# A change to a kernel

A Trainium2 kernel in raw Bass. Each change is traced through the code before it is run; then its result is given, and at the end why.

## The inputs

The reference program's inputs, by name, type and shape:

~~~text
x: float32 [6250, 128]
src: int32 [100000]
dst: int32 [100000]
edge_type_4: int32 [100000]
edge_type_64: int32 [100000]
edge_weight1: float32 [100000, 1]
L0_gnn_W1: float32 [4, 256, 128]
L0_gnn_b1: float32 [4, 128]
L0_gnn_W2: float32 [4, 128, 128]
L0_gnn_b2: float32 [4, 128]
L0_gnn_attn_w: float32 [4, 256]
L0_gnn_attn_b: float32 [4]
L0_gnn_w_ih: float32 [384, 128]
L0_gnn_w_hh: float32 [384, 128]
L0_gnn_b_ih: float32 [384]
L0_gnn_b_hh: float32 [384]
L0_gnn_ln_gamma: float32 [128]
L0_gnn_ln_beta: float32 [128]
L1_gnn_high_atts: float32 [1, 128]
L1_gnn_diff_atts: float32 [1, 128]
L2_gnn_weight: float32 [8, 128, 128]
L2_gnn_w_comp: float32 [64, 8]
L2_gnn_h_bias: float32 [128]
L2_gnn_loop_weight: float32 [128, 128]
L3_gnn_W1: float32 [128, 128]
L3_gnn_b1: float32 [128]
L3_gnn_W2: float32 [128, 128]
L3_gnn_b2: float32 [128]
L3_gnn_W3: float32 [128, 128]
L3_gnn_b3: float32 [128]
~~~

## The kernel

This version passes the check below. Parts that the changes do not touch are left out, as marked.

~~~python
import numpy as np
import concourse.bass as bass
from concourse import mybir
from contextlib import ExitStack
F32 = mybir.dt.float32
BF16 = mybir.dt.bfloat16
I32 = mybir.dt.int32
ALU = mybir.AluOpType
ACT = mybir.ActivationFunctionType
AX = mybir.AxisListType.X
ds = bass.ds
P = 128
N, E, H = 6250, 100000, 128
TYPES, RELS, BASES = 4, 64, 8
# ... lines 15 to 17 left out
NW = -(-N // P) + 1
NP = NW * P
LASTW, LASTN = N // P, N % P
EC = -(-E // P)
# ... lines 22 to 28 left out
GROUPS = TILES // G
TP = TILES + STEP
SLOTS = P * TILES
BUCKETS = TYPES * NW
REAL = TYPES * (NW - 1)
CHUNK = REAL // 2
VG = -(-(TILES + (TYPES - 1) * (NW - 1)) // G)
VT = VG * G
COLS = 4
KG = -(-EC // COLS)
BATCH = 4
PF, SF = 6, 2
F_SRC, F_SRCT, F_KEYB, F_KEY, F_REL, F_WEIGHT = range(6)
SW = H + 2
# ... lines 43 to 48 stand in the diff
def bcast_last(ap, n):
    return ap.unsqueeze(2).to_broadcast([ap.shape[0], ap.shape[1], n])
class Scope:
    def __init__(self, nc, name):
        self.nc, self.name, self.ctx, self.work, self.sems = nc, name, ExitStack(), ExitStack(), []
# ... lines 54 to 65 left out
    def sb(self, name, shape, dt=F32):
        return self.ctx.enter_context(self.nc.sbuf_tensor(f"{self.name}_{name}", shape, dt))
    def ps(self, name, shape, dt=F32):
        return self.ctx.enter_context(self.nc.psum_tensor(f"{self.name}_{name}", shape, dt))
    def sem(self, name):
        self.sems.append(self.ctx.enter_context(self.nc.semaphore(f"{self.name}_{name}")))
        return self.sems[-1]
    def block(self):
        return self.work.enter_context(self.nc.Block())
def chained(engine, semaphore):
    count = [0]
    def link(instruction):
        count[0] += 1
        instruction.then_inc(semaphore, 1)
        engine.wait_ge(semaphore, count[0])
    return link
def wait(engine, semaphore, value):
    if not isinstance(value, int) or value > 0:
        engine.wait_ge(semaphore, value)
def for_windows(engine, body):
    for z in range(2):
        body(z, z, True)
    with engine.Fori(1, NW // 2) as i:
        for z in range(2):
            body(2 * i + z, z, False)
def for_groups(engine, stages, ring=R, groups=GROUPS):
# ... lines 92 to 111 left out
def gather_groups(pool, ring, freed, gathered, parts):
    for g in range(GROUPS):
        slot = g % ring
        wait(pool, freed, g - ring + 1)
# ... lines 116 to 120 left out
def flat(ap):
    return ap.rearrange("p a f -> p (a f)")
def bring_windows(pool, q, parts):
    def bring(w, z, first):
        wait(pool, q["turned"], w - 1)
        pool.sem_inc(q["turns"], 1)
        for whole, staged in parts:
            last = pool.tensor_copy(staged[:, z, :], flat(whole[:, ds(w, 1), :]))
        last.then_inc(q["brought"], 1)
    for_windows(pool, bring)
def for_steps(engine, stages):
    for_groups(engine, stages, 2, NW)
def norm_vector(v, link, q, X, Y, tmp, st, n, relu=True):
    link(v.tensor_reduce(st[:, 0, :], X[:, :, :], AX, ALU.add))
    link(v.tensor_scalar(st[:, 0, :], st[:, 0, :], 1.0 / H, None, ALU.mult))
    v.tensor_tensor(Y[:, :, :], X[:, :, :], bcast_last(st[:, 0, :], H), ALU.subtract).then_inc(q["centred"], 1)
    v.wait_ge(q["squared"], 2 * n + 1)
    link(v.tensor_reduce(st[:, 1, :], tmp[:, :, :], AX, ALU.add))
    v.tensor_scalar(st[:, 1, :], st[:, 1, :], 1.0 / H, EPS, ALU.mult, ALU.add).then_inc(q["centred"], 1)
# ... lines 140 to 148 left out
    act.activation(st[:, 2, :], st[:, 1, :], ACT.Sqrt).then_inc(q["squared"], 1)
def load_nodes(sp, X, x, loaded):
# ... lines 151 to 241 stand in the diff
        taken = [0]
        def view(n):
            taken[0] += n
            assert taken[0] <= (BUCKETS + 1) * SW
            return flat_region[:, taken[0] - n:taken[0]]
        src, dst, typ, rel = (view(EC).bitcast(I32) for _ in range(4))
        weight, bucket_d, slot_d = view(EC), view(EC), view(EC)
# ... lines 249 to 254 left out
        counted = view(2 * VT + 2 * GROUPS)
        total, first, u1, tb, c3 = (view(BUCKETS) for _ in range(5))
# ... lines 257 to 265 left out
        def after_norm(n):
            late[0] += n
# ... lines 268 to 281 stand in the diff
        spare_d, spare = s.sb("spare_d", [P, SPARE]), s.sb("spare", [P, SPARE])
        rowi, tilei = s.sb("rowi", [P, COLS * BATCH], I32), s.sb("tilei", [P, COLS * BATCH], I32)
        rowf, tilef = s.sb("rowf", [P, COLS * BATCH]), s.sb("tilef", [P, COLS * BATCH])
        cols = s.sb("cols", [P, 8])
        nti, nt, end, off = s.sb("nti", [P, NW], I32), s.sb("nt", [P, NW]), s.sb("end", [P, NW]), s.sb("off", [P, NW])
# ... lines 287 to 308 stand in the diff
            engine.dma_start(t[P - 1:P, 0:LAST_EC], a[(P - 1) * EC:E].rearrange("(p c) -> p c", p=1)).then_inc(semaphore, 16)
        @block.sync
        def _(sp):
# ... lines 312 to 321 left out
            sp.wait_ge(q["w_cleared"], 1)
            for t in range(TYPES):
                sp.dma_start(wa[:, t, 0:H], A["L0_gnn_W1"][t, 0:H, :]).then_inc(q["w_loaded"], 16)
# ... lines 325 to 332 stand in the diff
            for z in range(2):
                sp.wait_ge(stored_a[z], 16 * (NW // 2))
            for z in range(2):
                sp.wait_ge(K["scattered"][z], 16 * (EC // 2))
            sp.dma_start(K["slots"][:, :, :], D["slots_d"][0:SLOTS, :].rearrange("(p t) f -> p t f", t=TILES)).then_inc(q["slots_in"], 16)
            sp.wait_ge(q["slots_in"], 16)
        @block.gpsimd
        def _(pool):
            link = chained(pool, q["pool"])
            pool.iota(K["iota"][:, :], [[1, K["iota"].shape[1]]], base=0, channel_multiplier=0,
                      allow_small_or_imprecise_dtypes=True).then_inc(q["iota"], 1)
            pool.iota(K["pid"][:, :], [[0, 1]], base=0, channel_multiplier=1,
                      allow_small_or_imprecise_dtypes=True).then_inc(q["iota"], 1)
# ... lines 346 to 350 left out
            pool.iota(spare[:, :], [[P, SPARE]], base=SLOTS + P - 1, channel_multiplier=0,
                      allow_small_or_imprecise_dtypes=True).then_inc(q["iota"], 1)
            pool.iota(c3, [[TYPES - 1, NW], [1, TYPES]], base=1, channel_multiplier=0,
                      allow_small_or_imprecise_dtypes=True).then_inc(q["iota"], 1)
# ... lines 355 to 360 stand in the diff
                if c % (COLS * BATCH) == 0:
                    pool.wait_ge(q["rows_d"], c // (COLS * BATCH) + 1)
# ... lines 363 to 365 left out
        def _(act):
# ... lines 367 to 374 left out
            act.activation(payd[:, :, F_KEY], keyi, ACT.Copy).then_inc(q["paid"], 1)
            act.activation(pays[:, :, 0].bitcast(I32), dst, ACT.Copy)
            act.wait_ge(q["keys"], 2)
            act.activation(pays[:, :, 1], keyi_s, ACT.Copy).then_inc(q["paid_s"], 1)
# ... lines 379 to 396 stand in the diff
            for t, value in ((src, NP), (dst, NP), (typ, 0), (rel, 0)):
                v.memset(t[:, LAST_EC:EC], value)
            link(v.memset(weight[:, LAST_EC:EC], 0.0))
            v.nop().then_inc(q["cleared"], 1)
            v.memset(X[:, LASTW:NW, :], 0.0).then_inc(q["x_cleared"], 1)
            v.memset(K["ones"][:, :], 1.0)
# ... lines 403 to 424 stand in the diff
            link(v.tensor_scalar(nti[:, :], ntd, float(P - 1), None, ALU.add))
            link(v.tensor_scalar(nti[:, :], nti[:, :], 7, None, ALU.logical_shift_right))
            link(v.tensor_scalar(ntd, nti[:, :], 1.0, None, ALU.max))
            link(v.tensor_tensor_scan(endd, ntd, K["ones"][:, 0:NW], 0.0, ALU.add, ALU.mult))
            link(v.tensor_tensor(offd, endd, ntd, ALU.subtract))
            starts = first.rearrange("p (w t) -> p w t", t=TYPES)
# ... lines 431 to 437 stand in the diff
            link(v.tensor_scalar(spare_d[:, :], wini[:, LAST_EC:EC], float(NW), None, ALU.is_equal))
            link(v.tensor_tensor(spare_d[:, :], spare_d[:, :], spare[:, :], ALU.mult))
            def rows_of(slot, row, done):
                def rows(c0, c1):
                    n = c1 - c0
                    at = slot[:, c0:c1]
# ... lines 444 to 448 left out
                    link(v.tensor_scalar(rowi[:, 0:n], rowi[:, 0:n], P - 1, None, ALU.bitwise_and))
                    v.tensor_copy(tilef[:, 0:n], tilei[:, 0:n])
# ... lines 451 to 457 stand in the diff
            link(v.tensor_scalar(tb, inti[:, 0:BUCKETS], -1.0, None, ALU.add))
            tiles_of = tb.rearrange("p (w t) -> p w t", t=TYPES)
# ... lines 460 to 463 left out
            v.nop().then_inc(q["ends"], 1)
            v.wait_ge(q["cols"], 1)
            v.wait_ge(D_.used, 2 * KG)
# ... lines 467 to 471 left out
            v.tensor_scalar(passed_w[:, :], tcol[0:NW, 0:TP], cols[0:NW, 4:5], None, ALU.is_ge).then_inc(q["passed"], 1)
# ... lines 473 to 499 left out
            v.nop().then_inc(q["tabled"], 1)
            v.tensor_scalar(wini, src, 7, None, ALU.logical_shift_right)
            link(v.tensor_scalar(keyi_s, src, P - 1, None, ALU.bitwise_and))
            v.nop().then_inc(q["keys"], 1)
# ... lines 504 to 506 left out
            v.memset(wb[:, :, :], 0.0)
            v.memset(bias[:, :, :], 0.0).then_inc(q["w_cleared"], 1)
# ... lines 509 to 529 stand in the diff
            n = K["iota"].shape[1]
            for first_t in range(0, TP, n):
                width = min(n, TP - first_t)
                o = v.tensor_scalar(tcol_s[:, first_t:first_t + width], K["iota"][0:NW, 0:width], float(first_t), None, ALU.add)
            link(o)
            v.tensor_scalar(passed_s, tcol_s, cols[0:NW, 4:5], None, ALU.is_ge).then_inc(q["passed"], 1)
            v.wait_ge(q["table"], 2)
            for h in range(2):
# ... lines 538 to 545 stand in the diff
                    pe.matmul(bank[0:CHUNK, 4, 2 * n + c:2 * n + c + 1], row[0:1, c * CHUNK:(c + 1) * CHUNK], K["ones"][0:1, 0:1], start=True, stop=True)
            pe.matmul(bank[0:NW, 4, 4:5], endd[0:1, :], K["ones"][0:1, 0:1], start=True, stop=True).then_inc(q["cols"], 1)
            pe.wait_ge(q["passed"], 1)
            for h in range(2):
                pe.matmul(bank[0:1, 6 + h, 0:TP // 2], K["ones"][0:NW, 0:1], passed_w[:, h * (TP // 2):(h + 1) * (TP // 2)], start=True, stop=True)
                for c in range(2):
                    pe.matmul(bank[:, h, 0:VT // 2], K["ones"][0:CHUNK, :], passed_u[:, c, h * (VT // 2):(h + 1) * (VT // 2)], start=(c == 0), stop=(c == 1))
# ... lines 553 to 564 stand in the diff
                    m = pe.matmul(pa[:, c, 0:half], hT[:, z, :], wa[:, 2 * c:2 * c + 2, :].rearrange("p a c -> p (a c)"), start=True, stop=True)
# ... lines 566 to 579 stand in the diff
            for h in range(2):
                m = pe.matmul(bank[0:1, 6 + h, 0:TP // 2], K["ones"][0:NW, 0:1], passed_s[:, h * (TP // 2):(h + 1) * (TP // 2)], start=True, stop=True)
            m.then_inc(q["table"], 1)
def load_windows_of(nc, K, side, g, before=0):
    if isinstance(g, int):
        first = max(G * g - before, 0)
        at = slice(first, G * (g + 1))
    else:
        at = ds(g * G - before, G + before)
    _, windows = nc.values_load_multi_w_load_instructions(
        K["tile_win"][0:1, side, at], engines=[mybir.EngineType.DVE], min_val=0, max_val=NW - 1,
        skip_runtime_bounds_check_because="the chip clamps the windows to NW - 1 as it works them out")
    return [windows[0]] * (G + before - len(windows)) + list(windows)
def edges0(nc, A, D, K, region):
    with Scope(nc, "edge0") as s:
        place = K["x"][:, :, :].rearrange("p w h -> p (w h)")
        used = [0]
        def view(n):
            used[0] += n
            return place[:, used[0] - n:used[0]]
        rows = view(R0 * G * SW).rearrange("p (r c) -> p r c", c=SW)
# ... lines 601 to 603 left out
        hot = s.sb("hot", [P, 4, G, P])
# ... lines 605 to 607 left out
        q = {n: s.sem(n) for n in ("counted", "hot", "turned", "copied", "summed", "scored", "hidden", "product", "added",
# ... lines 609 to 611 left out
        slots, regs = K["slots"], K["regs"]
# ... lines 613 to 620 left out
        def _(sp):
            def tile_in(g, slot, turn):
                sp.wait_ge(gathered[slot], 16 * G * (turn + 1))
                sp.sem_inc(q["tiles_in"], 1)
            def tile_out(g, slot, turn):
                at = slice(g, g + 1) if isinstance(g, int) else ds(g, 1)
# ... lines 627 to 638 left out
        def _(v):
            v.memset(hidden[:, :, :, H + 1:H + 2], 1.0).then_inc(q["counted"], 1)
            tile_and_bucket = {}
            def hots(g, slot):
                words = tile_and_bucket[g] = load_registers(mybir.EngineType.DVE, REG_DVE, G * g, G, TILES * 256 - 1)
                wait(v, q["product"], g - 3)
                for j in range(G):
                    tile = (words[j] >> 8).with_bounds(min_val=0, max_val=TILES - 1)
                    o = v.tensor_scalar(hot[:, slot, j, :], K["iota"][:, 0:P], slots[:, ds(tile, 1), F_KEYB],
                                        K["negoff"][:, G * g + j:G * g + j + 1], ALU.subtract, ALU.is_equal)
                o.then_inc(q["hot"], 1)
            def accumulate(g, slot):
                words = tile_and_bucket.pop(g)
                v.wait_ge(q["product"], g + 1)
                for j in range(G):
                    at = flat(sums[:, ds((words[j] & 255).with_bounds(min_val=0, max_val=BUCKETS - 1), 1), :])
# ... lines 655 to 709 left out
    hid, X = K["h"], K["x"]
# ... lines 711 to 714 left out
        pieces = s.sb("pieces", [RELS, BASES, 3], BF16)
# ... lines 716 to 719 left out
        place = X[:, :, :].rearrange("p w h -> p (w h)")
        used = [0]
        def view(n, z=1, parts=P):
            used[0] += n
            assert used[0] <= NW * H
            at = place[0:parts, used[0] - n:used[0]]
            return at.rearrange("p (z c) -> p z c", z=z) if z > 1 else at
# ... lines 727 to 731 left out
        hT = view(2 * MANY, 2)
        cT, aT = view(MANY, parts=TYPES), view(MANY)
        r = view(MANY)
        z_, arg, new, out = (s.sb(n, [P, MANY]) for n in ("update", "arg", "new", "out"))
# ... lines 736 to 739 left out
        rows = flat_region[:, NW * H:NW * (H + HW)].rearrange("p (w c) -> p w c", w=NW)
# ... lines 741 to 751 left out
        slots = K["slots"]
# ... lines 753 to 812 left out
            def turn(b, u):
                wait(pe, q["odd_out" if u % 2 else "even_out"], 3 * b + u // 2)
                for n, w in enumerate(windows(b)):
                    if u < TYPES:
                        m = pe.transpose(p_t[:, u % 2, n * P:(n + 1) * P], acc[:, w, u, 0:H], K["ident"][:, :])
                    elif u == TYPES:
                        m = pe.transpose(p_t[:, u % 2, n * P:(n + 1) * P], hid[:, w, :], K["ident"][:, :])
                    else:
                        m = pe.transpose(p_t[0:TYPES, u % 2, n * P:(n + 1) * P], acc[:, w, :, H], K["ident"][:, :])
                m.then_inc(q["turned"], 1)
# ... lines 823 to 923 left out
                v.tensor_scalar(relhot[:, slot, :, :], p_r[:, slot, :].rearrange("p (g n) -> p g n", g=G), K["pid"][0:RELS, 0:1], None,
                                ALU.is_equal).then_inc(q["relhot_done"], 1)
# ... lines 926 to 1000 left out
        slots = s.sb("slots", [P, TP, SF])
        rows = s.sb("rows", [P, R1, G, HW])
# ... lines 1003 to 1010 left out
        row = s.sb("row", [1, 2, TP])
# ... lines 1012 to 1076 left out
                v.tensor_tensor(other[:, slot % 2, :, :], bcast_mid(K["iota"][:, 0:P], G),
                                bcast_last(slots[:, ds(g * G, G), 1], P), ALU.not_equal).then_inc(q["other_done"], 1)
# ... lines 1079 to 1135 left out
            def products(g, slot, turn):
                z = slot % 2
                pe.wait_ge(q["prob_done"], g + 1)
                wait(pe, q["scaled_done"], g - 1)
                for j in range(G):
                    m = pe.matmul(p_u[:, z, j // 2, (j % 2) * HW:(j % 2) * HW + H + 1], prob[:, z, j, :], rows[:, slot, j, 0:H + 1], start=True, stop=True)
                m.then_inc(q["sums"], 1)
            for_groups(pe, [(1, turn_scores), (3, products), (2, turn_weights)], R1)
def finish1(nc, A, D, K, acc):
    X, hid = K["x"], K["h"]
# ... lines 1146 to 1165 left out
def tables2(nc, A, D, K, acc):
    hid = K["h"]
    C = BASES * H
# ... lines 1169 to 1171 left out
        bias = s.sb("bias", [1, H])
        hs, hT = s.sb("hs", [P, 2, H]), s.sb("hT", [P, 2, P])
# ... lines 1174 to 1201 left out
            def turn(w, z, _):
                wait(pe, q["copied"], w - 1)
                pe.wait_ge(q["brought"], w + 1)
                pe.transpose(p_t[:, z, 0:P], hs[:, z, :], K["ident"][:, :]).then_inc(q["turned"], 1)
            def products(w, z, _):
                pe.wait_ge(q["copied"], w + 1)
                wait(pe, q["out_a"], w - 1)
                wait(pe, q["out_b"], 2 * (w - 1))
                for c in range(2):
                    pe.matmul(p_z[:, z, c, :], hT[:, z, :], wt[:, 4 * c:4 * c + 4, :].rearrange("p b h -> p (b h)"), start=True, stop=True)
                pe.matmul(p_l[:, z, 0:H], hT[:, z, :], wl[:, :], start=True, stop=False)
                pe.matmul(p_l[:, z, 0:H], K["ones"][0:1, :], bias[:, :], start=False, stop=True).then_inc(q["product"], 1)
# ... lines 1214 to 1216 left out
            def turned(w, z, _):
                act.wait_ge(q["turned"], w + 1)
                wait(act, q["product"], w - 1)
                act.activation(hT[:, z, :], p_t[:, z, 0:P], ACT.Copy).then_inc(q["copied"], 1)
# ... lines 1221 to 1235 left out
def edges2(nc, D, K, acc):
    C = BASES * H
# ... lines 1238 to 1241 left out
        rows = s.sb("rows", [P, R, G, C])
# ... lines 1243 to 1248 left out
        slots = K["slots"]
# ... lines 1250 to 1269 left out
            def hots(g, slot):
                wait(v, q["product"], g - 1)
                v.tensor_tensor(onehot[:, slot % 2, :, :], bcast_mid(K["iota"][:, 0:P], G),
                                bcast_last(slots[:, ds(g * G, G), F_KEY], P), ALU.is_equal).then_inc(q["onehot_done"], 1)
# ... lines 1274 to 1309 left out
            def products(g, slot, turn):
                z = slot % 2
                pe.wait_ge(q["onehot_done"], g + 1)
                pe.wait_ge(q["scaled"], g + 1)
                pe.wait_ge(q["chain"], LINKS * (g + 1))
                wait(pe, q["added"], G * (g - 1))
                for j in range(G):
                    at = p_m[:, z, j * P:(j + 1) * P]
                    for n, b in enumerate(PARTS):
                        m = pe.matmul(at, onehot[:, z, j, :], rows[:, slot, j, b * H:(b + 1) * H], start=(n == 0), stop=(n == len(PARTS) - 1))
                m.then_inc(q["product"], 1)
            for_groups(pe, [(0, products)])
def finish2(nc, A, D, K, acc):
    X, hid = K["x"], K["h"]
# ... lines 1324 to 1337 left out
    hid = K["h"]
    with Scope(nc, f"tab3_{layer}") as s:
        wt = s.sb("wt", [P, H])
        hs, hT = s.sb("hs", [P, 2, H]), s.sb("hT", [P, 2, P])
# ... lines 1342 to 1361 left out
            def turn(w, z, _):
                wait(pe, q["copied"], w - 1)
                pe.wait_ge(q["brought"], w + 1)
                pe.transpose(p_t[:, z, 0:P], hs[:, z, :], K["ident"][:, :]).then_inc(q["turned"], 1)
            def products(w, z, _):
                pe.wait_ge(q["copied"], w + 1)
                wait(pe, q["out"], w - 1)
                pe.matmul(p_y[:, z, 0:H], hT[:, z, :], wt[:, :], start=True, stop=True).then_inc(q["product"], 1)
# ... lines 1370 to 1385 left out
        rows = s.sb("rows", [P, R3, G, H])
        onehot = s.sb("onehot", [P, 2, G, P])
        psum = s.ps("psum", [P, 2, 512])
# ... lines 1389 to 1391 left out
        slots = K["slots"]
# ... lines 1393 to 1399 left out
            def hots(g, slot, turn):
                wait(v, q["product"], g - 1)
                v.tensor_tensor(onehot[:, slot % 2, :, :], bcast_mid(K["iota"][:, 0:P], G),
                                bcast_last(slots[:, ds(g * G, G), F_KEY], P), ALU.is_equal).then_inc(q["onehot_done"], 1)
# ... lines 1404 to 1413 left out
            def products(g, slot, turn):
                pe.wait_ge(q["onehot_done"], g + 1)
                pe.wait_ge(gathered[slot], 16 * G * (turn + 1))
                wait(pe, q["added"], G * (g - 1))
                for j in range(G):
                    m = pe.matmul(psum[:, slot % 2, j * P:(j + 1) * P], onehot[:, slot % 2, j, :], rows[:, slot, j, :], start=True, stop=True)
                m.then_inc(q["product"], 1)
            for_groups(pe, [(0, products)], R3)
def finish3(nc, A, out, K, layer, acc, own):
    X, hid = K["x"], K["h"]
    last = layer == 3
    with Scope(nc, f"fin3_{layer}") as s:
        bias = s.sb("bias", [P, H])
# ... lines 1427 to 1449 left out
def build(nc, A, out, stop=99):
# ... lines 1451 to 1460 left out
        K = {
            "iota": s.sb("iota", [P, BUCKETS]), "pid": s.sb("pid", [P, 1]), "ones": s.sb("ones", [P, P]), "ident": s.sb("ident", [P, P]),
            "iota_b": s.sb("iota_b", [P, BUCKETS], BF16),
            "ident_b": s.sb("ident_b", [P, P], BF16),
            "regs": s.sb("regs", [P, VG * (2 * G + 1)], I32),
            "dis": s.sb("dis", [P, NW]),
# ... lines 1467 to 1471 left out
        K["slots"] = s.sb("slots", [P, TILES, PF])
# ... lines 1473 to 1507 left out
    A = {n: nc.dram_tensor(f"in_{n}", a.shape, mybir.dt.from_np(a.dtype), kind="ExternalInput").ap() for n, a in laid.items()}
# ... lines 1509 to 1512 left out
~~~

## The check

Each version is built for the chip and then run in the instruction-level simulator with its race detector on. The run must end, and the outputs must be finite and agree with the reference within bounds. A version can fail by a data race, a semaphore race, a deadlock, NaN or inf, wrong values, a read of memory that it has not written, or a refusal by the build. The simulator fills memory that was never written with NaN and refuses most reads of bytes that still belong to an earlier tile.

## Change 1, to the kernel above

~~~diff
--- before.py
+++ after.py
@@ -43,6 +43,10 @@
 HW = H + 4
 LAG0 = 3
 MANY = 4 * P
+QH, QB = KG // 2, 28
+QR = 3 * QB
+BLOCKS = KG // QB
+assert QH * 2 == KG and BLOCKS * QB == KG and QR <= P and QH <= P
 REG_DVE, REG_PE, REG_SP = 32, 64, 96
 def bcast_mid(ap, n):
     return ap.unsqueeze(1).to_broadcast([ap.shape[0], n, ap.shape[1]])
@@ -151,91 +155,97 @@
     sp.dma_start(X[:, 0:LASTW, :], x[0:LASTW * P, :].rearrange("(w p) h -> p w h", p=P)).then_inc(loaded, 16)
     sp.dma_start(X[0:LASTN, LASTW, :], x[LASTW * P:N, :]).then_inc(loaded, 16)
 class Ranking:
-    def __init__(self, s, K, name, n, ring, bucket, slot, psum, total, moves, place):
+    def __init__(self, s, K, name, n, ring, bucket, slot, psum, count_bank, total, base_banks, together, place):
         self.K, self.n, self.ring, self.bucket, self.slot, self.psum = K, n, ring, bucket, slot, psum
-        self.total, self.moves = total, moves
+        self.count_bank, self.total, self.base_banks, self.together = count_bank, total, base_banks, together
         self.per = 512 // n if n > 128 else COLS
-        self.next, self.part = place(n).bitcast(I32), place(n).bitcast(I32)
-        self.pieces = place(n).bitcast(BF16).rearrange("p (z n) -> p z n", z=2)
-        self.hot, self.used, self.summed, self.moved, self.based, self.ranked, self.picked = (
-            s.sem(f"{name}_{x}") for x in ("hot", "used", "summed", "moved", "based", "ranked", "picked"))
+        self.counts = place(2 * n)[0:QH, :].rearrange("p (h n) -> p h n", h=2)
+        self.whole = place(n)[0:QR, :].bitcast(I32)
+        self.pieces = place(BLOCKS * n // 2)[0:QR, :].bitcast(BF16).rearrange("p (b n) -> p b n", b=BLOCKS)
+        self.own = place(2 * COLS * n).rearrange("p (z c) -> p z c", z=2) if together else None
+        self.hot, self.used, self.counted, self.totalled, self.firsts, self.based, self.pieced, self.ranked, self.owned, self.picked = (
+            s.sem(f"{name}_{x}") for x in ("hot", "used", "counted", "totalled", "firsts", "based", "pieced", "ranked", "owned", "picked"))
     def columns(self, k):
         return range(COLS * k, min(COLS * (k + 1), EC))
     def hot_of(self, i, j, count=1):
         return self.ring[:, i % 4, j * self.n:(j + count) * self.n]
     def hots(self, v, i):
         wait(v, self.used, i - 3)
-        wait(v, self.picked, i - KG - 3)
-        for j, c in enumerate(self.columns(i % KG)):
-            o = v.tensor_scalar(self.hot_of(i, j), self.K["iota_b"][:, 0:self.n], self.bucket[:, c:c + 1], None, ALU.is_equal)
-        o.then_inc(self.hot, 1)
-    def count_hots(self, v):
-        for k in range(KG):
-            self.hots(v, k)
+        wait(v, self.owned if self.together else self.picked, i - KG - 3)
+        columns = self.columns(i % KG)
+        if self.together:
+            c0, n = columns[0], len(columns)
+            v.tensor_tensor(self.hot_of(i, 0, n).rearrange("p (c b) -> p c b", b=self.n), bcast_mid(self.K["iota"][:, 0:self.n], n),
+                            bcast_last(self.bucket[:, c0:c0 + n], self.n), ALU.is_equal).then_inc(self.hot, 1)
+        else:
+            for j, c in enumerate(columns):
+                o = v.tensor_scalar(self.hot_of(i, j), self.K["iota_b"][:, 0:self.n], self.bucket[:, c:c + 1], None, ALU.is_equal)
+            o.then_inc(self.hot, 1)
+    def count(self, pe, k):
+        pe.wait_ge(self.hot, k + 1)
+        h, q, n = k // QH, k % QH, len(self.columns(k))
+        row = self.K["slide"][:, QH - 1 - q:2 * QH - 1 - q]
+        for j in range(n):
+            m = pe.matmul(self.count_bank[0:QH, h * self.n:(h + 1) * self.n], row, self.hot_of(k, j),
+                          start=(q == 0 and j == 0), stop=(q == QH - 1 and j == n - 1))
+        m.then_inc(self.used, 1)
+    def take_counts(self, v):
         v.wait_ge(self.used, KG)
-    def count(self, pe):
-        for k in range(KG):
-            pe.wait_ge(self.hot, k + 1)
-            n = len(self.columns(k))
-            for j in range(n):
-                m = pe.matmul(self.total, self.K["ones_b"][:, :], self.hot_of(k, j), start=(k == 0 and j == 0), stop=(k == KG - 1 and j == n - 1))
-            m.then_inc(self.used, 1)
-    def rank(self, pe):
-        def group_sum(k):
-            pe.wait_ge(self.hot, KG + k + 1)
-            wait(pe, self.moved, k - 1)
-            n = len(self.columns(k))
-            for j in range(n):
-                m = pe.matmul(self.moves[k % 2], self.K["ones_b"][:, :], self.hot_of(KG + k, j), start=(j == 0), stop=(j == n - 1))
-            m.then_inc(self.summed, 1)
-        def slots(k):
-            pe.wait_ge(self.based, k + 1)
-            wait(pe, self.picked, k - 1)
-            n = len(self.columns(k))
-            for first in range(0, n, self.per):
-                count = min(self.per, n - first)
-                bank = self.psum[k % 2][first // self.per][:, 0:count * self.n]
-                def columns_from(j):
-                    return bank[:, (j - first) * self.n:].rearrange("p (c b) -> p c b", b=self.n)
-                pe.matmul(columns_from(first), self.K["ones_b"][:, :], bcast_mid(self.pieces[:, k % 2, :], count), start=True, stop=False)
-                for j in range(first + count - 1):
-                    at = max(j + 1, first)
-                    pe.matmul(columns_from(at), self.K["ones_b"][:, :], bcast_mid(self.hot_of(KG + k, j), first + count - at),
-                              start=False, stop=False)
-                m = pe.matmul(bank, self.K["before_b"][:, :], self.hot_of(KG + k, first, count), start=False, stop=True)
-            m.then_inc(self.ranked, 1)
-            pe.nop().then_inc(self.used, 1)
-        group_sum(0)
-        for k in range(KG):
-            if k + 1 < KG:
-                group_sum(k + 1)
-            slots(k)
-    def next_slots(self, v, link, k):
-        if k:
-            v.wait_ge(self.summed, k)
-            link(v.tensor_tensor(self.next[:, :], self.next[:, :], self.moves[(k - 1) % 2], ALU.add))
-            v.nop().then_inc(self.moved, 1)
-        link(v.tensor_tensor(self.part[:, :], self.next[:, :], self.K["masks"][:, 0:1].to_broadcast([P, self.n]), ALU.bitwise_and))
-        wait(v, self.ranked, k - 1)
-        v.tensor_copy(self.pieces[:, k % 2, :], self.part[:, :]).then_inc(self.based, 1)
-    def pick(self, v, link, rows):
-        self.hots(v, KG)
-        self.hots(v, KG + 1)
-        self.next_slots(v, link, 0)
-        for k in range(KG):
-            if k + 2 < KG:
-                self.hots(v, KG + k + 2)
-            if k + 1 < KG:
-                self.next_slots(v, link, k + 1)
-            v.wait_ge(self.ranked, k + 1)
-            for j, c in enumerate(self.columns(k)):
+        v.tensor_copy(self.counts, self.count_bank[0:QH, 0:2 * self.n].rearrange("p (h n) -> p h n", h=2)).then_inc(self.counted, 1)
+    def totals(self, pe):
+        pe.wait_ge(self.counted, 1)
+        for h in range(2):
+            m = pe.matmul(self.total, self.K["ones"][0:QH, :], self.counts[:, h, :], start=(h == 0), stop=(h == 1))
+        m.then_inc(self.totalled, 1)
+    def base(self, pe, b, first):
+        wait(pe, self.pieced, b - 1)
+        at = self.base_banks[b % 2][0:QR, 0:self.n]
+        for h in range(2):
+            pe.matmul(at, self.K["rows_before"][0:QH, 2 * b + h, :], self.counts[:, h, :], start=(h == 0), stop=False)
+        pe.matmul(at, self.K["ones"][0:1, 0:QR], first[0:1, :], start=False, stop=True).then_inc(self.based, 1)
+    def cut(self, v, link, b):
+        v.wait_ge(self.based, b + 1)
+        link(v.tensor_copy(self.whole, self.base_banks[b % 2][0:QR, 0:self.n]))
+        link(v.tensor_tensor(self.whole, self.whole, self.K["masks"][0:QR, 0:1].to_broadcast([QR, self.n]), ALU.bitwise_and))
+        v.tensor_copy(self.pieces[:, b, :], self.whole).then_inc(self.pieced, 1)
+    def slots(self, pe, k):
+        pe.wait_ge(self.hot, KG + k + 1)
+        pe.wait_ge(self.pieced, k // QB + 1)
+        wait(pe, self.owned if self.together else self.picked, k - 1)
+        n = len(self.columns(k))
+        chosen = self.K["choose"][:, k % QB:k % QB + 1].to_broadcast([QR, P])
+        for first in range(0, n, self.per):
+            count = min(self.per, n - first)
+            bank = self.psum[k % 2][first // self.per][:, 0:count * self.n]
+            def columns_from(j):
+                return bank[:, (j - first) * self.n:].rearrange("p (c b) -> p c b", b=self.n)
+            pe.matmul(columns_from(first), chosen, bcast_mid(self.pieces[:, k // QB, :], count), start=True, stop=False)
+            for j in range(first + count - 1):
+                at = max(j + 1, first)
+                pe.matmul(columns_from(at), self.K["ones_b"][:, :], bcast_mid(self.hot_of(KG + k, j), first + count - at),
+                          start=False, stop=False)
+            m = pe.matmul(bank, self.K["before_b"][:, :], self.hot_of(KG + k, first, count), start=False, stop=True)
+        m.then_inc(self.ranked, 1)
+        pe.nop().then_inc(self.used, 1)
+    def pick(self, v, k, rows):
+        v.wait_ge(self.ranked, k + 1)
+        columns = self.columns(k)
+        if self.together:
+            c0, n = columns[0], len(columns)
+            own = self.own[:, k % 2, 0:n * self.n]
+            wait(v, self.picked, k - 1)
+            v.tensor_tensor(own, self.hot_of(KG + k, 0, n), self.psum[k % 2][0][:, 0:n * self.n], ALU.mult).then_inc(self.owned, 1)
+            v.wait_ge(self.owned, k + 1)
+            v.tensor_reduce(self.slot[:, c0:c0 + n], own.rearrange("p (c b) -> p c b", b=self.n), AX, ALU.add).then_inc(self.picked, 1)
+        else:
+            for j, c in enumerate(columns):
                 at = self.psum[k % 2][j // self.per][:, (j % self.per) * self.n:(j % self.per + 1) * self.n]
                 o = v.tensor_tensor_reduce(self.hot_of(KG + k, j), self.hot_of(KG + k, j), at,
                                            1.0, 0.0, ALU.mult, ALU.add, self.slot[:, c:c + 1])
             o.then_inc(self.picked, 1)
-            if k % BATCH == BATCH - 1 or k == KG - 1:
-                v.wait_ge(self.picked, k + 1)
-                rows(COLS * (k // BATCH) * BATCH, min(COLS * (k + 1), EC))
+        if k % BATCH == BATCH - 1 or k == KG - 1:
+            v.wait_ge(self.picked, k + 1)
+            rows(COLS * (k // BATCH) * BATCH, min(COLS * (k + 1), EC))
 def prologue(nc, A, D, K, region):
     with Scope(nc, "pro") as s:
         flat_region = region[:, :, :].rearrange("p b c -> p (b c)")
@@ -268,14 +278,14 @@
             assert late[0] <= NW * H
             return flat_x[:, late[0] - n:late[0]]
         wa, wb = (after_norm(TYPES * SW).rearrange("p (t c) -> p t c", c=SW) for _ in range(2))
-        bias = after_norm(TYPES * SW)[0:1, :].rearrange("p (t c) -> p t c", c=SW)
+        bias = after_norm(TYPES * SW).rearrange("p (t c) -> p t c", c=SW)
         after_norm(2 * TP - 3 * TYPES * SW)
         hot_s = after_norm(4 * COLS * NW // 2).bitcast(BF16).rearrange("p (z c) -> p z c", z=4)
         tcol_s, passed_s = (flat_x[0:NW, n * TP:(n + 1) * TP] for n in range(2))
         assert 2 * TP <= late[0]
         bucket_s, slot_s = after_norm(EC), after_norm(EC)
         oa = after_norm(2 * TYPES * SW).rearrange("p (z c) -> p z c", z=2)
-        hs, hT = (after_norm(2 * P).rearrange("p (z c) -> p z c", z=2) for _ in range(2))
+        hT = after_norm(2 * P).rearrange("p (z c) -> p z c", z=2)
         payd = K["slots"][:, 0:EC, :]
         pays = K["pays"]
         row_d, row_s = s.sb("row_d", [P, EC], I32), K["row_s"]
@@ -287,22 +297,34 @@
         st = s.sb("st", [P, 3, NW])
         masks = s.sb("masks_f", [P, 4])
         K["masks"] = s.sb("masks", [P, 1], I32)
-        K.update({n: s.sb(n, [P, P], BF16) for n in ("ones_b", "before_b", "rest_b")})
+        K.update({n: s.sb(n, [P, P], BF16) for n in ("ones_b", "before_b")})
+        K["slide"], K["choose"] = s.sb("slide", [P, 2 * QH - 1], BF16), s.sb("choose", [QR, QB], BF16)
+        K["rows_before"] = view(2 * BLOCKS * QR)[0:QH, :].rearrange("p (b r) -> p b r", r=QR)
+        group_of = s.sb("group_of", [P, QR])
+        piece = s.sb("piece", [P, 3])
         bank = s.ps("bank", [P, 8, 512])
         names = ("memset", "iota", "made", "cleared", "loaded_d", "loaded_r", "patterned", "zeroed", "keys", "paid", "paid_s", "rows_d", "rows_s",
                  "dve", "pool", "cols", "passed", "table", "tabled", "ends", "x_cleared", "x_loaded", "centred", "squared", "normed",
-                 "w_cleared", "w_loaded", "turned", "copied", "pa_done", "pb_done", "pa_out", "pb_out", "brought", "slots_in")
+                 "w_cleared", "w_loaded", "turned", "copied", "pa_done", "pb_done", "pa_out", "pb_out", "triangles", "slots_in")
         q = {n: s.sem(n) for n in names}
         stored_a = [s.sem(f"stored_a{z}") for z in range(2)]
         D_ = Ranking(s, K, "d", BUCKETS, hot_d, bucket_d, slot_d, [[bank[:, 2 * z + h, :] for h in range(2)] for z in range(2)],
-                     bank[:, 5, 0:BUCKETS], [bank[:, 4 + 2 * z, 0:BUCKETS] for z in range(2)], view)
+                     bank[:, 5, :], bank[:, 4, 0:BUCKETS], [bank[:, 6 + z, :] for z in range(2)], False, view)
+        assert taken[0] <= REAL * SW
         S_ = Ranking(s, K, "s", NW, hot_s, bucket_s, slot_s, [[bank[:, 4 + z, :]] for z in range(2)],
-                     bank[:, 0, 0:NW], [bank[:, 1 + z, 0:NW] for z in range(2)], after_norm)
+                     bank[:, 4, :], bank[:, 5, 0:NW], [bank[:, 4 + z, :] for z in range(2)], True, after_norm)
         X, hid = K["x"], K["h"]
         half = TYPES * SW // 2
         ptr, pa, pb = bank[:, 6:8, :], bank[:, 0:2, :], bank[:, 2:4, :]
         taba = D["tab_src"].rearrange("(w p t) c -> w p (t c)", p=P, t=TYPES)
         block = s.block()
+        def counted_with(w):
+            return range(min(16 * w, KG), min(16 * (w + 1), KG))
+        def ranked_with(w):
+            n = w - COUNTING
+            return range(max(min(6 * n, KG), 0), max(min(6 * (n + 1), KG), 0))
+        COUNTING = -(-KG // 16)
+        assert 6 * (NW - COUNTING) >= KG
         def edge_array(engine, t, a, semaphore):
             for p0, p1 in ((0, 112), (112, P - 1)):
                 engine.dma_start(t[p0:p1, :], a[p0 * EC:p1 * EC].rearrange("(p c) -> p c", c=EC)).then_inc(semaphore, 16)
@@ -325,8 +347,9 @@
                 sp.dma_start(wb[:, t, 0:H], A["L0_gnn_W1"][t, H:2 * H, :]).then_inc(q["w_loaded"], 16)
                 sp.dma_start(wa[:, t, H:H + 1], A["L0_gnn_attn_w"][t, 0:H].rearrange("(p a) -> p a", a=1)).then_inc(q["w_loaded"], 16)
                 sp.dma_start(wb[:, t, H:H + 1], A["L0_gnn_attn_w"][t, H:2 * H].rearrange("(p a) -> p a", a=1)).then_inc(q["w_loaded"], 16)
-            sp.dma_start(bias[0:1, :, 0:H], A["L0_gnn_b1"].rearrange("(a t) h -> a t h", a=1)).then_inc(q["w_loaded"], 16)
-            sp.dma_start(bias[0:1, :, H], A["L0_gnn_attn_b"].rearrange("(a t) -> a t", a=1), allow_slow_non_contiguous=True).then_inc(q["w_loaded"], 16)
+            for t in range(TYPES):
+                sp.dma_start(bias[:, t, 0:H], A["L0_gnn_b1"][t:t + 1, :].to_broadcast([P, H])).then_inc(q["w_loaded"], 16)
+                sp.dma_start(bias[:, t, H:H + 1], A["L0_gnn_attn_b"][t:t + 1].rearrange("(a b) -> a b", a=1).to_broadcast([P, 1])).then_inc(q["w_loaded"], 16)
             for w in range(NW):
                 sp.wait_ge(q["pa_out"], w + 1)
                 sp.dma_start(taba[w, :, :], oa[:, w % 2, :]).then_inc(stored_a[w % 2], 16)
@@ -355,6 +378,14 @@
             pool.iota(tcol, [[1, VT]], base=0, channel_multiplier=0, allow_small_or_imprecise_dtypes=True).then_inc(q["iota"], 1)
             pool.iota(tlast, [[G, GROUPS]], base=G - 1, channel_multiplier=0,
                       allow_small_or_imprecise_dtypes=True).then_inc(q["iota"], 1)
+            pool.iota(group_of[:, :].rearrange("p (a b) -> p a b", a=3), [[0, 3], [1, QB]], base=0, channel_multiplier=0,
+                      allow_small_or_imprecise_dtypes=True).then_inc(q["iota"], 1)
+            pool.wait_ge(q["iota"], 7)
+            for b in range(BLOCKS):
+                for h in range(2):
+                    o = pool.tensor_scalar(K["rows_before"][:, 2 * b + h, :], group_of[0:QH, :], float(QB * b - QH * h), K["pid"][0:QH, 0:1],
+                                           ALU.add, ALU.is_gt)
+            o.then_inc(q["triangles"], 1)
             pool.wait_ge(q["zeroed"], 32)
             pool.wait_ge(q["paid"], 3)
             for c in range(EC):
@@ -379,18 +410,21 @@
             act.wait_ge(q["zeroed"], 32)
             norm_scalar(act, q, hid, tmp, st, 0)
             act.wait_ge(q["normed"], 1)
-            def bring(w, z, turn):
-                wait(act, q["turned"], w - 1)
-                act.activation(hs[:, z, :], flat(hid[:, ds(w, 1), :]), ACT.Copy).then_inc(q["brought"], 1)
-            def evacuate(w, z, turn):
+            def turned(w):
+                z = w % 2
                 act.wait_ge(q["turned"], w + 1)
                 wait(act, q["pb_done"], w - 1)
                 act.activation(hT[:, z, :], ptr[:, z, 0:P], ACT.Copy).then_inc(q["copied"], 1)
+            def source_rows(w):
+                z = w % 2
                 act.wait_ge(q["pa_done"], w + 1)
-                if not isinstance(w, int) or w > 1:
-                    act.wait_ge(stored_a[z], (w - z) * 8)
+                wait(act, stored_a[z], (w - z) * 8)
                 act.activation(oa[:, z, :].rearrange("p (a c) -> p a c", a=2), pa[:, :, 0:half], ACT.Copy).then_inc(q["pa_out"], 1)
-            for_steps(act, [(0, bring), (1, evacuate)])
+            turned(0)
+            for w in range(NW):
+                if w + 1 < NW:
+                    turned(w + 1)
+                source_rows(w)
         @block.vector
         def _(v):
             link = chained(v, q["dve"])
@@ -403,22 +437,31 @@
             v.memset(K["ones_b"][:, :], 1.0)
             v.wait_ge(q["iota"], 2)
             link(v.tensor_scalar(K["ident"][:, :], K["iota"][:, 0:P], K["pid"][:, 0:1], None, ALU.is_equal))
-            v.tensor_scalar(masks[:, 0:1], K["pid"][:, 0:1], 0.0, 63.0, ALU.is_equal, ALU.mult)
-            v.tensor_scalar(masks[:, 1:2], K["pid"][:, 0:1], 1.0, 63.0 * 64, ALU.is_equal, ALU.mult)
-            link(v.tensor_scalar(masks[:, 2:3], K["pid"][:, 0:1], 2.0, 63.0 * 64 * 64, ALU.is_equal, ALU.mult))
+            v.tensor_scalar(piece[:, 0:1], K["pid"][:, 0:1], 0.0, None, ALU.is_ge)
+            v.tensor_scalar(piece[:, 1:2], K["pid"][:, 0:1], float(QB), None, ALU.is_ge)
+            link(v.tensor_scalar(piece[:, 2:3], K["pid"][:, 0:1], float(2 * QB), None, ALU.is_ge))
+            v.tensor_scalar(masks[:, 0:1], piece[:, 0:1], 63.0, None, ALU.mult)
+            v.tensor_scalar(masks[:, 1:2], piece[:, 1:2], 63.0 * 64 - 63.0, None, ALU.mult)
+            link(v.tensor_scalar(masks[:, 2:3], piece[:, 2:3], 63.0 * 64 * 64 - 63.0 * 64, None, ALU.mult))
             link(v.tensor_reduce(masks[:, 3:4], masks[:, 0:3], AX, ALU.add))
             v.tensor_copy(K["masks"][:, :], masks[:, 3:4])
             v.tensor_copy(K["ident_b"][:, :], K["ident"][:, :])
             v.tensor_scalar(K["before_b"][:, :], K["iota"][:, 0:P], K["pid"][:, 0:1], None, ALU.is_gt)
-            v.tensor_scalar(K["rest_b"][:, :], K["iota"][:, 0:P], K["pid"][:, 0:1], None, ALU.is_le)
+            v.memset(K["slide"][:, :], 0.0)
             link(v.tensor_copy(K["iota_b"][:, :], K["iota"][:, 0:BUCKETS]))
+            link(v.memset(K["slide"][:, QH - 1:QH], 1.0))
+            link(v.tensor_tensor(K["choose"][:, :], K["ident"][0:QR, 0:QB], K["ident"][0:QR, QB:2 * QB], ALU.add))
+            link(v.tensor_tensor(K["choose"][:, :], K["choose"][:, :], K["ident"][0:QR, 2 * QB:QR], ALU.add))
             v.wait_ge(q["loaded_d"], 16 * 6)
             v.tensor_scalar(wini, dst, 7, None, ALU.logical_shift_right)
             link(v.tensor_scalar(keyi, dst, P - 1, None, ALU.bitwise_and))
             v.nop().then_inc(q["keys"], 1)
             link(v.scalar_tensor_tensor(bucket_d, wini, float(TYPES), typ, ALU.mult, ALU.add))
-            D_.count_hots(v)
+            for k in range(KG):
+                D_.hots(v, k)
+            D_.take_counts(v)
             v.wait_ge(q["iota"], 6)
+            v.wait_ge(D_.totalled, 1)
             link(v.tensor_copy(total, D_.total))
             by_type = total.rearrange("p (w t) -> p w t", t=TYPES)
             link(v.tensor_reduce(ntd, by_type, AX, ALU.add))
@@ -431,7 +474,9 @@
             link(v.tensor_scalar(starts[:, :, 0], offd, float(P), None, ALU.mult))
             for t in range(1, TYPES):
                 link(v.tensor_tensor(starts[:, :, t], starts[:, :, t - 1], by_type[:, :, t - 1], ALU.add))
-            link(v.tensor_copy(D_.next[:, :], first))
+            v.nop().then_inc(D_.firsts, 1)
+            D_.hots(v, KG)
+            D_.cut(v, link, 0)
             v.wait_ge(q["loaded_r"], 16 * 9)
             v.scalar_tensor_tensor(payd[:, :, F_SRCT].bitcast(I32), src, float(TYPES), typ, ALU.mult, ALU.add).then_inc(q["paid"], 1)
             v.scalar_tensor_tensor(payd[:, :, F_KEYB], bucket_d, float(P), keyi, ALU.mult, ALU.add).then_inc(q["paid"], 1)
@@ -451,7 +496,14 @@
                     link(v.tensor_copy(rowf[:, 0:n], rowi[:, 0:n]))
                     v.scalar_tensor_tensor(row[:, c0:c1], rowf[:, 0:n], float(TILES), tilef[:, 0:n], ALU.mult, ALU.add).then_inc(done, 1)
                 return rows
-            D_.pick(v, link, rows_of(slot_d, row_d, q["rows_d"]))
+            rows = rows_of(slot_d, row_d, q["rows_d"])
+            D_.hots(v, KG + 1)
+            for k in range(KG):
+                if k % QB == QB // 2 and k // QB + 1 < BLOCKS:
+                    D_.cut(v, link, k // QB + 1)
+                if k + 2 < KG:
+                    D_.hots(v, KG + k + 2)
+                D_.pick(v, k, rows)
             link(v.tensor_tensor(u1, first, total, ALU.add))
             link(v.tensor_scalar(inti[:, 0:BUCKETS], u1, float(P - 1), None, ALU.add))
             link(v.tensor_scalar(inti[:, 0:BUCKETS], inti[:, 0:BUCKETS], 7, None, ALU.logical_shift_right))
@@ -509,21 +561,35 @@
             link(v.tensor_copy(bucket_s, wini))
             v.wait_ge(q["paid_s"], 1)
             v.nop().then_inc(q["normed"], 1)
-            def evacuate(w, z, turn):
+            v.wait_ge(q["w_loaded"], 16 * 6 * TYPES)
+            def target_rows(w):
                 v.wait_ge(q["pb_done"], w + 1)
-                v.tensor_copy(flat(region[:, ds(TYPES * w + 1, TYPES), :]).rearrange("p (a c) -> p a c", a=2),
-                              pb[:, :, 0:half]).then_inc(q["pb_out"], 1)
-            for_windows(v, evacuate)
-            S_.count_hots(v)
-            v.wait_ge(q["pb_out"], NW)
-            link(v.tensor_copy(off[:, :], S_.total))
-            link(v.tensor_scalar(nti[:, :], off[:, :], float(P - 1), None, ALU.add))
-            link(v.tensor_scalar(nti[:, :], nti[:, :], 7, None, ALU.logical_shift_right))
-            link(v.tensor_copy(nt[:, :], nti[:, :]))
-            link(v.tensor_tensor_scan(end[:, :], nt[:, :], K["ones"][:, 0:NW], 0.0, ALU.add, ALU.mult))
-            link(v.tensor_tensor(off[:, :], end[:, :], nt[:, :], ALU.subtract))
-            link(v.tensor_scalar(S_.next[:, :], off[:, :], float(P), None, ALU.mult))
-            S_.pick(v, link, rows_of(slot_s, row_s, q["rows_s"]))
+                v.tensor_tensor(flat(region[:, TYPES * w + 1:TYPES * w + 1 + TYPES, :]).rearrange("p (a c) -> p a c", a=2),
+                                pb[:, :, 0:half], bias[:, :, :].rearrange("p (a t) c -> p a (t c)", a=2), ALU.add).then_inc(q["pb_out"], 1)
+            rows = rows_of(slot_s, row_s, q["rows_s"])
+            for w in range(NW):
+                if w == COUNTING:
+                    S_.take_counts(v)
+                    v.wait_ge(S_.totalled, 1)
+                    link(v.tensor_copy(off[:, :], S_.total))
+                    link(v.tensor_scalar(nti[:, :], off[:, :], float(P - 1), None, ALU.add))
+                    link(v.tensor_scalar(nti[:, :], nti[:, :], 7, None, ALU.logical_shift_right))
+                    link(v.tensor_copy(nt[:, :], nti[:, :]))
+                    link(v.tensor_tensor_scan(end[:, :], nt[:, :], K["ones"][:, 0:NW], 0.0, ALU.add, ALU.mult))
+                    link(v.tensor_tensor(off[:, :], end[:, :], nt[:, :], ALU.subtract))
+                    link(v.tensor_scalar(off[:, :], off[:, :], float(P), None, ALU.mult))
+                    v.nop().then_inc(S_.firsts, 1)
+                    for b in range(BLOCKS):
+                        S_.cut(v, link, b)
+                    S_.hots(v, KG)
+                    S_.hots(v, KG + 1)
+                for k in counted_with(w):
+                    S_.hots(v, k)
+                target_rows(w)
+                for k in ranked_with(w):
+                    if k + 2 < KG:
+                        S_.hots(v, KG + k + 2)
+                    S_.pick(v, k, rows)
             v.nop().then_inc(q["ends"], 1)
             v.wait_ge(q["cols"], 2)
             link(v.tensor_copy(cols[0:NW, 4:5], bank[0:NW, 7, 0:1]))
@@ -538,8 +604,16 @@
                 v.tensor_scalar(K["tile_win"][0:1, 1, h * (TP // 2):(h + 1) * (TP // 2)], bank[0:1, 6 + h, 0:TP // 2], float(NW - 1), None, ALU.min)
         @block.tensor
         def _(pe):
-            D_.count(pe)
-            D_.rank(pe)
+            for k in range(KG):
+                D_.count(pe, k)
+            D_.totals(pe)
+            pe.wait_ge(q["triangles"], 1)
+            pe.wait_ge(D_.firsts, 1)
+            D_.base(pe, 0, first)
+            for k in range(KG):
+                if k % QB == QB // 4 and k // QB + 1 < BLOCKS:
+                    D_.base(pe, k // QB + 1, first)
+                D_.slots(pe, k)
             pe.wait_ge(q["ends"], 1)
             for n, row in enumerate((u1, tb)):
                 for c in range(2):
@@ -553,12 +627,14 @@
             for c in range(2):
                 m = pe.matmul(bank[:, 2, 0:GROUPS], K["ones"][0:CHUNK, :], passed_t[:, c, :], start=(c == 0), stop=(c == 1))
             m.then_inc(q["table"], 1)
-            pe.wait_ge(q["w_loaded"], 16 * (2 + 4 * TYPES))
+            pe.wait_ge(q["w_loaded"], 16 * 6 * TYPES)
             pe.wait_ge(q["tabled"], 1)
-            def products(w, z, first):
+            pe.wait_ge(q["normed"], 1)
+            def turn(w):
                 wait(pe, q["copied"], w - 1)
-                pe.wait_ge(q["brought"], w + 1)
-                pe.transpose(ptr[:, z, 0:P], hs[:, z, :], K["ident"][:, :]).then_inc(q["turned"], 1)
+                pe.transpose(ptr[:, w % 2, 0:P], hid[:, w, :], K["ident"][:, :]).then_inc(q["turned"], 1)
+            def products(w):
+                z = w % 2
                 pe.wait_ge(q["copied"], w + 1)
                 wait(pe, q["pa_out"], w)
                 for c in range(2):
@@ -566,14 +642,25 @@
                 m.then_inc(q["pa_done"], 1)
                 wait(pe, q["pb_out"], w)
                 for c in range(2):
-                    pe.matmul(pb[:, c, 0:half], hT[:, z, :], wb[:, 2 * c:2 * c + 2, :].rearrange("p a c -> p (a c)"), start=True, stop=False)
-                    m = pe.matmul(pb[:, c, 0:half], K["ones"][0:1, :], bias[0:1, 2 * c:2 * c + 2, :].rearrange("p a c -> p (a c)"), start=False, stop=True)
+                    m = pe.matmul(pb[:, c, 0:half], hT[:, z, :], wb[:, 2 * c:2 * c + 2, :].rearrange("p a c -> p (a c)"), start=True, stop=True)
                 m.then_inc(q["pb_done"], 1)
-            for_windows(pe, products)
+            turn(0)
+            for w in range(NW):
+                if w + 1 < NW:
+                    turn(w + 1)
+                if w == COUNTING:
+                    S_.totals(pe)
+                    pe.wait_ge(S_.firsts, 1)
+                    for b in range(BLOCKS):
+                        S_.base(pe, b, off)
+                    pe.wait_ge(S_.pieced, BLOCKS)
+                products(w)
+                for k in counted_with(w):
+                    S_.count(pe, k)
+                for k in ranked_with(w):
+                    S_.slots(pe, k)
             pe.wait_ge(q["pa_out"], NW)
             pe.wait_ge(q["pb_out"], NW)
-            S_.count(pe)
-            S_.rank(pe)
             pe.wait_ge(q["ends"], 2)
             pe.matmul(bank[0:NW, 7, 0:1], end[0:1, :], K["ones"][0:1, 0:1], start=True, stop=True).then_inc(q["cols"], 1)
             pe.wait_ge(q["passed"], 2)
~~~

### Trace

1. Hunks in order.
- New constants QH, QB, QR, BLOCKS.
- `Ranking` rewritten: per-group counts by a sliding row into `count_bank`, totals from them, block bases, pieces, slots, picks.
- `bias` takes 128 partitions; `hs` goes.
- New `slide`, `choose`, `rows_before`, `group_of`, `piece`; semaphore `triangles` replaces `brought`; banks of `D_` and `S_` reassigned.
- Bias DMAs become broadcasts.
- Pool builds `rows_before`.
- ACT, DVE and PE run static window loops, with the source ranking woven in.

2. Constants: NW=50, EC=782, KG=196, BUCKETS=200, QH=98, QB=28, QR=84, BLOCKS=7. 98·2=196 and 7·28=196. COUNTING=13, and 6·37=222 ≥ 196. Every assertion on these holds.

3. Does the sliding row select the right count row? `slide` is one only at column 97. The slice from 97-q has its one at index q: q=0 reads columns 97..194 of 195, q=97 reads 0..97. Group 98 restarts at q=0 with `start=True`. Group 195 has columns 780 and 781, and j=1 stops. The second start clears bits over the bank, but the Trainium skill's PSUM page says data stays, and the first group is already closed. For D, 400 columns fit a bank. The zero memset of `slide` precedes a link, and only then is the one written.

4. Are the bases correct? `rows_before` is `r%28 + 28b - 98h > p`, which says that group p+98h precedes group 28b+r%28, an exclusive prefix. The third matmul adds `first` or `off`. Masks are 63 for partitions 0..27, 63+3969=4032 for 28..55, and 258048 from 56. `choose` column g has ones at g, g+28, g+56, so the pieces sum back to the base. Each piece is six bits, exact in BF16. A zero-stepped weight operand lies within the step range that the skill gives for fast weight load.

5. Who fills `rows_before`? Pool, after `wait_ge(q["iota"], 7)`. Printed increments are iota, pid, spare, c3, tcol, tlast, group_of: seven, matching DVE's existing wait for six. PE waits for `triangles`. Reads of `masks`, `choose` and `slide` follow linked DVE writes. `first` is complete before `D_.firsts`.

6. Can D deadlock? DVE makes the hots of 196 groups, PE counts them and DVE copies the counts; PE waits `counted`, writes bank 4, DVE reads it and signals `firsts`. Hots 196 needs used 193, already met. `cut(0)` needs `base(0)`, which PE issues next. Middle: PE issues base 1 before slots 7, DVE cuts it at k=14, and slots 28 needs pieced 2. Base 3 at k=63 needs pieced 2, met since k=14. Last: base 6 at 147, cut at 154, slots from 168. Banks 6/7 for bases, 0..3 for slots and 4/5 for total/counts stay disjoint.

7. Does the nop on `used` allow early overwriting of a hot? The skill says that a trailing nop does not prove matmul completion. Hots 198+k reuses the buffer of 194+k. In the steady ranking phase it also waits `owned` or `picked` for k-1, so pick k-2 has passed `ranked`, attached to a matmul. In counting, `used` sits on the matmul itself. That closes the question for both rankings.

8. Window pipeline. PE: turn 0, turn 1, products 0, turn 2, products 1. ACT: turned 0, turned 1, source 0, turned 2. Turn 2 needs copied 1; turned 2 needs pb_done 1, which frees hT slot 0; products 1 needs pa_out 1 and pb_out 1. At w=0 DVE's hots 4 waits used 1, while PE's products 0 needs nothing from DVE, then counts. At w=1, target_rows 0 precedes hots 16. For w=2, `(w-z)*8` is 16, the first store; w=49 gives 384, 24 stores. No cycle appears.

9. The w=13 junction. Groups 192..195 are counted with w=12. DVE copies bank 4, PE totals into bank 5, DVE copies it and signals `firsts`. Bases alternate banks 4/5; base 2 waits pieced 1, so bank 4 is read out. PE waits pieced 7 before products 13 and slots 0. DVE hots 196 and 197, then target_rows 13, then ranks 0..5. Slots 2 needs hots 198, which DVE issues before pick 0. Ranks finish at w=45. Windows use banks 0..3 and 6..7, so banks 4/5 meet no ACT access.

10. Is `rows_before` overwritten by target rows before S reads it? Window 12 ends at flat column 53·130=6890. Seven EC views take 5474, five bucket views take 1000, and `counted`, with VT and GROUPS from hundreds of tiles, takes over 2000; all precede `rows_before`, which starts above 8400. Target_rows 13 follows all seven cuts, each waiting for its base matmul. Safe.

11. Consecutive S cuts rewrite `whole` while the previous piece copy may be finishing. Is that unordered? Both are DVE instructions; the skill calls the queue strict FIFO and says the next op does not start until the pipe empties. Its stale-data warning concerns read-after-write, and here every read of `whole` follows a link. The later write is not such a read. Some detector risk remains.

12. Target rows: PB [P,2,260], bias [P,2,260] and region [P,2,260] agree; one PSUM input. The 24 loads match `16 * 6 * TYPES`, and DVE waits. Column 129 keeps the zero memset. `passed_s` later overwrites bias only after `cols` 2, past all target rows.

13. Direct transposes read `hid` after `normed`, the same gate ACT had. Bank 7's final matmul follows pa_out 50, hence ACT's last `turned`. The `own` double buffer waits `picked` k-1, and `owned` k+1 precedes its reduce. S temporaries grow to 725 columns, against `hs` freeing 256; the late sum with TP near 850 stays under 6400. Extra SBUF tiles net about 0.5 KiB, and the total cannot be formed from the print.

14. The riskiest new access is S reading `rows_before` and writing banks 4/5 amid the window loop; offsets above 8400, `pe.wait_ge(S_.pieced, BLOCKS)` and the cuts' `based` waits close it. No fault was found; a pass is expected, with residual risk in `whole` and in unseen lines.

Verdict before the run: it passes the check (chance of passing: 80 in 100).

### Result

The version failed with a data race.

~~~text
RaceCondition: Single-core race (core 0)
WRITE(all_x) without proper synchronization with prior op READ(all_x) which is DVE instruction #3763, but this WRITE is only synchronized with DVE instructions through #3762.
Prior Instruction I-7271 : DVE TensorCopy wait:S[pro_dve]>=279 out=[dt.bfloat16@all_x_set+10276:[[12800, 84], [1, 50]]] in=[dt.int32@all_x_set+5088:[[6400, 84], [1, 50]]]  update:S[pro_s_pieced]++1
Current Instruction I-7273 : DVE TensorCopy wait:S[pro_s_based]>=2 out=[dt.int32@all_x_set+5088:[[6400, 84], [1, 50]]] in=[dt.float32@pro_bank_set+2560:[[4096, 84], [1, 50]]]  update:S[pro_dve]++1
~~~

## Trying a fix

I-7271 is the DVE copy in `S_.cut(v, link, 0)`: it reads `whole` into `pieces` and raises `pieced`. I-7273 is the first copy of cut 1, waiting for `based` 2, and it rewrites the same `whole`, 84 partitions by 50. DVE is known complete only through #3762; the reader is #3763. In `cut`, the two links precede the reading copy, and `base` 1 waits for no `pieced`, so `based` 2 does not imply that the copy ended. The change's back-to-back `for b in range(BLOCKS)` of `S_.cut` exposes this. Step 11 named the pair but let queue order stand in for completion. One repair is to make cut b wait for the b earlier copies. `cut` is the place, since it serves both rankings; the printed double buffers `own` and `hot_of` already wait.

~~~diff
--- before.py
+++ after.py
@@ -206,4 +206,5 @@
     def cut(self, v, link, b):
         v.wait_ge(self.based, b + 1)
+        wait(v, self.pieced, b)
         link(v.tensor_copy(self.whole, self.base_banks[b % 2][0:QR, 0:self.n]))
         link(v.tensor_tensor(self.whole, self.whole, self.K["masks"][0:QR, 0:1].to_broadcast([QR, self.n]), ALU.bitwise_and))
~~~

Before cut b writes `whole`, `pieced` at b proves that all b earlier copies have read it; cut 0 adds no wait. Those increments come from earlier DVE instructions that need nothing later, so no deadlock arises, and no count or space changes. The D cuts gain the same guard. What remains is the part of the run after the source cuts, which the first fault hid: source slots, picks, the last windows and the later stages. Chance of passing: 85 in 100.

The patched version passed the check.

The run confirms that waiting on `pieced` removes the reported race and that later stages pass; the patched version was not run on a chip. The patch cures the fault. For D, linked work already gave that order. Making `base` b wait for `pieced` b would serve too. The try calls `hot_of` a double buffer; it is a ring of four, `i % 4`.

## Why change 1 failed

The rule, from the message: a same-engine write after a read needs proof that the read completed, and a link before the reader covers only earlier instructions. Before the change, the next call of `next_slots` linked an addition into `next` before rewriting `part`, and that link covered the unlinked `pieces` copy.

Chip harm is unclear. The Trainium skill's VectorE page says that an instruction that is not held may start early, but its measured stale cases are read-after-write.

The trace in hindsight. Step 11 found the exact pair and closed it wrongly: "The later write is not such a read." It took strict FIFO and the drain as enough for a write after a read, and left out the VectorE page's warning that a next instruction which is not held starts earlier. Its own remark that detector risk remains was the part to follow up: nothing on DVE awaited the last copy before the next `link(v.tensor_copy(self.whole, ...))`.

D was protected by its spacing: cut 1 comes at k=14, after linked work in `rows`. The patched version gives S the same order by a wait, without spacing. Step 10's "above 8400" rests on sizes not fully printed, though its argument needs only 6890 or more.

To carry over. When a helper that ends in an unlinked read of a scratch buffer is called back to back, check that a wait for an increment on that read or on a later compute instruction of its engine, or an explicit drain, stands before the next call's first write to the buffer, on the same engine too. A semaphore from another engine counts only if what its producer had waited for implies that the read ended.
